# A change to a kernel

A Trainium2 kernel in Tile for eight cores. Each change is traced through the code before it is run; then its result is given, and at the end why.

## The inputs

From the reference program:

~~~python
kernel_name = 'mk_adj_preln_d4_adj_r2_9ab509'
~~~

The reference program's inputs, by name, type and shape, before any split over the cores:

~~~text
x: bfloat16 [128, 128, 256]
adj: bfloat16 [128, 128, 128]
L0_gnn_W1: bfloat16 [512, 256]
L0_gnn_b1: bfloat16 [512]
L0_gnn_gamma: bfloat16 [512]
L0_gnn_beta: bfloat16 [512]
L0_gnn_W2: bfloat16 [256, 512]
L0_gnn_b2: bfloat16 [256]
L1_gnn_W: bfloat16 [256, 256]
L1_gnn_b: bfloat16 [256]
L2_gnn_w: bfloat16 [256, 256]
L2_gnn_a: bfloat16 [256]
L3_gnn_W1: bfloat16 [256, 256]
L3_gnn_b1: bfloat16 [256]
L3_gnn_W2: bfloat16 [256, 256]
L3_gnn_b2: bfloat16 [256]
L3_gnn_W3: bfloat16 [256, 256]
L3_gnn_b3: bfloat16 [256]
~~~

## The kernel

This version passes the check below.

~~~python
from concourse import mybir
import concourse.bass as bass
from concourse.libnrt import PhysicalAddress, get_dma_mask_from_physical, logical_to_physical_core_id
A = mybir.AluOpType
F = mybir.ActivationFunctionType
E = mybir.EngineType
BF = mybir.dt.bfloat16
FP = mybir.dt.float32
G = 4
SIZES = (4, 4, 4, 2, 2)
NB = len(SIZES)
EPS = 1e-5
STAGGER = 3000.0
HOP = {"PE": 200.0, "DVE": 145.0, "ACT": 168.0, "POOL": 95.0, "SP": 0.0}
SLOTS = {"ps": 7, "r2": 30, "r1": 22, "r4": 6}
WINDOW, DENSE = 3000.0, 4200.0
def input_shard_spec():
    return {
        "x": (("core_a", "core_b", "hbm"), None, None),
        "adj": (("core_a", "core_b", "hbm"), None, None),
    }
class View:
    def __init__(self, buf, idx, post=()):
        self.buf, self.idx, self.post = buf, idx, post
        box = []
        idx = idx if isinstance(idx, tuple) else (idx,)
        for d, n in enumerate(buf.shape):
            s = idx[d] if d < len(idx) else slice(None)
            if isinstance(s, slice):
                lo, hi, _ = s.indices(n)
            else:
                lo, hi = s, s + 1
            box.append((lo, hi))
        self.box = box
        self.free = 1
        for lo, hi in box[1:]:
            self.free *= hi - lo
    def call(self, name, *a, **k):
        return View(self.buf, self.idx, (*self.post, (name, a, k)))
    def rearrange(self, *a, **k):
        return self.call("rearrange", *a, **k)
    def unsqueeze(self, *a):
        return self.call("unsqueeze", *a)
    def to_broadcast(self, *a):
        return self.call("to_broadcast", *a)
    def ap(self):
        ap = self.buf.real[self.idx]
        for name, a, k in self.post:
            ap = getattr(ap, name)(*a, **k)
        return ap
class Buf:
    def __init__(self, name, shape, dt, cls):
        self.name, self.shape, self.dt, self.cls = name, list(shape), dt, cls
        self.real = self.slot = None
        self.writes, self.reads = [], []
        self.users = 0
    def __getitem__(self, idx):
        return View(self, idx)
def overlap(a, b):
    return all(x[0] < y[1] and y[0] < x[1] for x, y in zip(a, b))
def resolve(x):
    if isinstance(x, View):
        return x.ap()
    return x
class Op:
    def __init__(self, n, alts, batch):
        self.n, self.alts, self.batch = n, alts, batch
        self.deps, self.succ = set(), []
        self.wbufs, self.bufs = [], []
        self.rank = 0.0
        self.cols = 0
class Plan:
    def __init__(self, tc, pools):
        self.tc, self.nc, self.pools = tc, tc.nc, pools
        self.ops = []
        self.batch = 0
        self.nps = 0
        self.lastload = None
    def eng(self, name):
        nc = self.nc
        return {"PE": nc.tensor, "DVE": nc.vector, "ACT": nc.scalar, "POOL": nc.gpsimd, "SP": nc.sync}[name]
    def cost(self, eng, meth, args, kw):
        views = [x for x in (*args, *kw.values()) if isinstance(x, View)]
        out = views[0]
        n = out.free
        ptrs = sum(1 for x in views[1:] if x.free == 1) if n > 1 else 0
        psum = any(x.buf.cls == "ps" for x in views)
        fp = any(x.buf.dt == FP and x.free > 1 for x in views) or psum
        if eng == "ACT":
            return (52 if psum else 95) + 0.83 * n + (0, 93, 185)[min(ptrs, 2)]
        if eng == "POOL":
            if A.pow in args:
                return 343 + 160 * n
            if meth == "memset":
                return 30 + 0.85 * n
            if ptrs:
                return 41 + 4.16 * n
            return 110 + 2.0 * n if n > 9 else 130
        if meth == "bn_stats":
            return 335
        if meth in ("bn_aggr", "reciprocal"):
            return 80
        if meth in ("scalar_tensor_tensor", "tensor_tensor_reduce"):
            return 69 + 1.04 * n + 60 * ptrs
        if meth == "tensor_copy" and psum and views[1].buf.dt == BF:
            return 69 + 0.6 * n
        if meth in ("tensor_scalar", "tensor_copy", "memset"):
            return 69 + (1.04 if fp else 0.26) * n + 60 * ptrs
        return 69 + (1.04 if fp else 0.52) * n
    def add(self, alts, reads, writes):
        op = Op(len(self.ops), alts, self.batch)
        for v in reads:
            for box, w in v.buf.writes:
                if overlap(box, v.box):
                    op.deps.add(w)
        for v in writes:
            for box, w in v.buf.writes:
                if overlap(box, v.box):
                    op.deps.add(w)
            for box, r in v.buf.reads:
                if overlap(box, v.box) and r is not op:
                    op.deps.add(r)
        op.deps.discard(op)
        for v in reads:
            v.buf.reads.append((v.box, op))
        for v in writes:
            v.buf.writes.append((v.box, op))
        op.wbufs = list({id(v.buf): v.buf for v in writes}.values())
        op.bufs = list({id(v.buf): v.buf for v in (*reads, *writes)}.values())
        for b in op.bufs:
            b.users += 1
        self.ops.append(op)
        return op
    def do(self, *alts):
        made = []
        for eng, meth, args, kw in alts:
            def emit(eng=eng, meth=meth, args=args, kw=kw):
                getattr(self.eng(eng), meth)(*[resolve(x) for x in args], **{k: resolve(x) for k, x in kw.items()})
            made.append((eng, self.cost(eng, meth, args, kw), emit))
        _, _, args, kw = alts[0]
        writes = [args[0]] + ([kw["accum_out"]] if "accum_out" in kw else [])
        reads = [x for x in (*args[1:], *[x for k, x in kw.items() if k != "accum_out"]) if isinstance(x, View)]
        return self.add(made, reads, writes)
    def load(self, eng, out, src, nbytes):
        def emit():
            self.eng(eng).dma_start(out=out.ap(), in_=src)
        op = self.add([(eng, 365.0 if eng == "SP" else 900.0, emit)], [], [out])
        op.dma = nbytes
        if self.lastload is not None:
            op.deps.add(self.lastload)
        self.lastload = op
        return op
    def order(self):
        ops = self.ops
        for op in ops:
            for d in sorted(op.deps, key=lambda d: d.n):
                d.succ.append(op)
        for op in reversed(ops):
            e, c, _ = op.alts[0]
            op.rank = c + HOP[e] + max((s.rank for s in op.succ), default=0.0)
        prio = lambda op: (STAGGER * op.batch - op.rank, op.n)
        left = {op: len(op.deps) for op in ops}
        ready = sorted([op for op in ops if not op.deps], key=prio)
        at = {op: 0.0 for op in ops}
        free = {e: 0.0 for e in HOP}
        slots = {c: {k: 0.0 for k in range(n)} for c, n in SLOTS.items()}
        users = {}
        end, out = {}, []
        dma_free = recv_free = 0.0
        now = 0.0
        stream, fills = [], 0
        pe_left = sum(1 for op in ops if op.alts[0][0] == "PE")
        while len(out) - fills < len(ops):
            picked = False
            for op in ready:
                if at[op] > now:
                    continue
                best = None
                for e, c, emit in op.alts:
                    f = max(now, free[e]) + c
                    if best is None or f < best[0]:
                        best = (f, e, c, emit)
                f, e, c, emit = best
                if free[e] > now:
                    continue
                need = [b for b in op.wbufs if b.cls in slots and b.slot is None]
                take, ok = [], True
                for b in need:
                    k = min((k for k, t in slots[b.cls].items() if t <= now and (b.cls, k) not in take), key=lambda k: slots[b.cls][k], default=None)
                    if k is None:
                        ok = False
                        break
                    take.append((b.cls, k))
                if not ok:
                    continue
                for b, (cls, k) in zip(need, take):
                    b.slot = k
                    slots[cls][k] = float("inf")
                op.emit = emit
                free[e] = now + c
                done = now + c
                if hasattr(op, "graphs"):
                    recv_free = max(recv_free, now + 1300) + 1250 * op.graphs
                    dma_free = max(dma_free + 1450 * op.graphs, recv_free + 500)
                    done = dma_free + 1500
                elif hasattr(op, "dma"):
                    dma_free = max(done + 700, dma_free) + op.dma / 360.0
                    done = dma_free + 900
                end[op] = done
                op.start, op.eng = now, e
                if e == "PE":
                    pe_left -= 1
                    stream.append((now, op.cols))
                out.append(op)
                ready.remove(op)
                for b in op.bufs:
                    b.users -= 1
                    b.last = max(getattr(b, "last", 0.0), done)
                    if not b.users and b.slot is not None:
                        slots[b.cls][b.slot] = b.last + 60
                for s in op.succ:
                    left[s] -= 1
                    at[s] = max(at[s], (now + c if hasattr(s, "dma") else done) + HOP[e])
                    if not left[s]:
                        ready.append(s)
                ready.sort(key=prio)
                picked = True
                break
            if not picked and pe_left and end.get(self.keep_op, now) + 150 < now and free["PE"] <= now:
                while stream and stream[0][0] < now - WINDOW:
                    stream.pop(0)
                if sum(n for _, n in stream) < DENSE:
                    f = Op(-1, [], 0)
                    f.emit, f.start, f.eng = self.keep_emit, now, "PE"
                    out.append(f)
                    stream.append((now, 256))
                    free["PE"] = now + 132.0
                    fills += 1
            if not picked:
                nxt = [at[op] for op in ready if at[op] > now] + [t for t in free.values() if t > now]
                nxt += [t for c in slots.values() for t in c.values() if now < t < float("inf")]
                assert nxt, "schedule is stuck"
                now = min(nxt)
        self.end = max(end.values())
        self.fills = fills
        return out
    def emit(self):
        for op in self.order():
            for b in op.wbufs:
                if b.real is None:
                    pool = self.pools["ps" if b.cls == "ps" else "cp" if b.cls == "c" else "sb"]
                    tag = f"{b.cls}.slot{b.slot}" if b.slot is not None else b.name
                    shape = b.shape
                    b.real = pool.tile(list(shape), b.dt, name=b.name, tag=tag, bufs=1)
            op.emit()
class K:
    def __init__(self, tc, ins, outs, pools):
        self.tc, self.ins, self.outs, self.nc = tc, ins, outs, tc.nc
        self.p = Plan(tc, pools)
        self.io = pools["io"]
        self.sink = pools["ps"].tile([128, 256], FP, name="sink", tag="sink", bufs=1)
    SMALL = ("adjn", "H", "HT", "dd", "HD", "A2", "A2s", "A1s", "ee", "AT", "ATs", "adjS", "adjT", "A1T")
    def c(self, shape, dt, name):
        return Buf(name, shape, dt, "c")
    def st(self, shape, dt, name):
        n = 2 if dt == BF else 4
        for s in shape[1:]:
            n *= s
        cls = {4096: "r4", 2048: "r2", 1024: "r1"}.get(n, "own")
        return Buf(name, shape, dt, cls)
    def pt(self, shape=(128, 512), dt=FP):
        self.p.nps += 1
        return Buf(f"p{self.p.nps}", shape, dt, "ps")
    def v(self, meth, *a, **k):
        return self.p.do(("DVE", meth, a, k))
    def a(self, *a, **k):
        return self.p.do(("ACT", "activation", a, k))
    def g(self, meth, *a, **k):
        return self.p.do(("POOL", meth, a, k))
    def copy(self, out, in_):
        return self.p.do(("ACT", "activation", (out, in_, F.Copy), {}), ("DVE", "tensor_copy", (out, in_), {}))
    def vg(self, meth, *a, **k):
        return self.p.do(("DVE", meth, a, k), ("POOL", meth, a, k))
    def relu_bias(self, out, in_, col):
        return self.p.do(("ACT", "activation", (out, in_, F.Relu), {"bias": col}), ("DVE", "tensor_scalar", (out, in_, col, 0.0, A.add, A.max), {}))
    def mm(self, groups):
        reads, writes, cost = [], [], 0.0
        for out, pairs in groups:
            writes.append(out)
            for l, r in pairs:
                reads += [l, r]
                cost += 0.515 * r.free if r.free > 8 else 25.0
        def emit():
            for out, pairs in groups:
                for i, (l, r) in enumerate(pairs):
                    self.nc.tensor.matmul(out.ap(), l.ap(), r.ap(), start=i == 0, stop=i == len(pairs) - 1)
        op = self.p.add([("PE", cost, emit)], reads, writes)
        op.cols = sum(r.free * (l.box[0][1] - l.box[0][0]) / 128 for _, pairs in groups for l, r in pairs)
        return op
    def tr(self, pairs, ident):
        def emit():
            for o, i in pairs:
                self.nc.tensor.transpose(o.ap(), i.ap(), ident.ap())
        op = self.p.add([("PE", 66.0 * len(pairs), emit)], [i for _, i in pairs] + [ident], [o for o, _ in pairs])
        op.cols = 128 * len(pairs)
        return op
    def consts(self):
        nc, ins, c = self.nc, self.ins, self.c
        v, g, mm, tr, pt = self.v, self.g, self.mm, self.tr, self.pt
        load = self.p.load
        self.ident = c([128, 128], BF, "ident")
        g("memset", self.ident[:, :], 1.0)
        idv = self.ident[:, :]
        self.p.add([("POOL", 240.0, lambda: nc.gpsimd.affine_select(
            out=idv.ap(), in_=idv.ap(), pattern=[[1, 128]], compare_op=A.is_equal, fill=0.0, base=0, channel_multiplier=-1))], [idv], [idv])
        self.ones = c([128, 128], BF, "ones")
        v("memset", self.ones[:, :], 1.0)
        self.one = self.ones[:, 0:1]
        junk = c([128, 256], BF, "junk")
        self.p.keep_op = v("memset", junk[:, :], 0.0)
        sink = Buf("sink", [128, 256], FP, "psx")
        sink.real = self.sink
        def keep():
            nc.tensor.matmul(sink.real[:, :], junk[:, 0:128].ap(), junk[:, :].ap(), start=True, stop=True)
        self.p.keep_emit = keep
        self.mhalf = c([128, G], FP, "mhalf")
        g("memset", self.mhalf[:, :], -0.5)
        warm = c([128, 1], FP, "warm")
        self.a(warm[:, :], self.one, F.Tanh)
        self.adjn, self.xn = [], []
        def batch_load(b):
            self.p.batch = b
            n, q0 = SIZES[b], sum(SIZES[:b])
            t = self.st([128, n, 128], BF, f"adjn{b}")
            load("SP", t[:, :, :], ins["adj"][q0:q0 + n].rearrange("g c e -> c g e"), n * 32768)
            self.adjn.append(t)
            t = self.st([128, n, 256], BF, f"xn{b}")
            load("SP", t[:, :, :], ins["x"][q0:q0 + n].rearrange("g c d -> c g d"), n * 65536)
            self.xn.append(t)
            self.p.batch = 0
        def wload(nm, k, d):
            t = c([128, k, d], BF, nm)
            load("SP", t[:, :, :], ins[nm][:, :].rearrange("(k p) d -> p k d", p=128), 128 * k * d * 2)
            return t
        def bload(nm, n):
            t = c([n, 256], BF, nm)
            load("SP", t[:, :], ins[nm][:].partition_broadcast(n), n * 512)
            return t
        batch_load(0)
        w1n = wload("L0_gnn_W1", 4, 256)
        batch_load(1)
        rows = c([16, 128], BF, "rows")
        for nm, lo, n in (("L0_gnn_b1", 0, 4), ("L0_gnn_gamma", 4, 4), ("L0_gnn_beta", 8, 4), ("L3_gnn_b1", 12, 2), ("L3_gnn_b2", 14, 2)):
            load("SP", rows[lo:lo + n, :], ins[nm][:].rearrange("(k p) -> k p", p=128), n * 256)
        w2n = wload("L0_gnn_W2", 2, 512)
        batch_load(2)
        b2b = bload("L0_gnn_b2", 9)
        for b in range(3, NB):
            batch_load(b)
        self.W_1 = wload("L1_gnn_W", 2, 256)
        b4 = bload("L1_gnn_b", 9)
        self.w_2 = wload("L2_gnn_w", 2, 256)
        ab = bload("L2_gnn_a", 128)
        self.W3 = [wload(f"L3_gnn_W{i}", 2, 256) for i in (1, 2, 3)]
        b3b = bload("L3_gnn_b3", 9)
        identf = c([128, 128], FP, "identf")
        v("tensor_copy", identf[:, :], self.ident[:, :])
        pr = pt([128, 16], BF)
        tr([(pr[:, :], rows[:, :])], self.ident[0:16, 0:16])
        cols = self.cols = c([128, 16], FP, "cols")
        v("tensor_copy", cols[:, :], pr[:, :])
        self.W1T = c([128, 2, 512], BF, "W1T")
        for dc in range(2):
            p = pt([128, 512], BF)
            tr([(p[:, hc * 128:(hc + 1) * 128], w1n[:, hc, dc * 128:(dc + 1) * 128]) for hc in range(4)], idv)
            self.copy(self.W1T[:, dc, :], p[:, :])
        W2T = self.st([128, 4, 256], BF, "W2T")
        for hp in range(2):
            p = pt([128, 2, 256], BF)
            tr([(p[:, k, oc * 128:(oc + 1) * 128], w2n[:, oc, (hp * 2 + k) * 128:(hp * 2 + k + 1) * 128]) for k in range(2) for oc in range(2)], idv)
            self.copy(W2T[:, hp * 2:hp * 2 + 2, :], p[:, :, :])
        gb = self.st([128, 4, 128], BF, "gb")
        bb = self.st([128, 4, 128], BF, "bb")
        for hc in range(4):
            v("tensor_scalar", gb[:, hc, :], self.ones[:, :], cols[:, 4 + hc:5 + hc], 1.0 / 512, A.mult, A.mult)
            v("tensor_scalar", bb[:, hc, :], self.ones[:, :], cols[:, 8 + hc:9 + hc], None, A.mult)
        p = pt([128, 2, 256])
        mm([(p[:, 0, :], [(gb[:, hc, :], W2T[:, hc, :]) for hc in range(4)])])
        mm([(p[:, 1, :], [(bb[:, hc, :], W2T[:, hc, :]) for hc in range(4)])])
        cm = self.st([128, 256], FP, "cm")
        self.copy(cm[:, :], p[:, 0, :])
        self.W2c = c([128, 4, 256], BF, "W2c")
        for hc in range(4):
            v("scalar_tensor_tensor", self.W2c[:, hc, :], W2T[:, hc, :], cols[:, 4 + hc:5 + hc], cm[:, :], A.mult, A.subtract)
        t8 = self.st([9, 256], FP, "t8")
        self.vg("tensor_scalar", t8[:, :], b2b[:, :], identf[0:9, 8:9], None, A.mult)
        self.selY = c([128, G, 256], BF, "selY")
        g("memset", self.selY[:, :, :], 0.0)
        for i in range(G):
            v("scalar_tensor_tensor", self.selY[0:9, i, :], p[0:9, 1, :], identf[0:9, 4 + i:5 + i], t8[:, :], A.mult, A.add)
        self.sel8 = c([128, G, 128], BF, "sel8")
        g("memset", self.sel8[:, :, :], 0.0)
        s2 = c([8, G], FP, "sel2")
        self.vg("tensor_tensor", s2[:, :], identf[0:8, 0:4], identf[0:8, 4:8], A.add)
        for i in range(G):
            self.vg("tensor_scalar", self.sel8[0:8, i, :], self.ones[0:8, :], s2[:, i:i + 1], None, A.mult)
        self.bsel = c([128, G, 256], BF, "bsel")
        g("memset", self.bsel[:, :, :], 0.0)
        for i in range(G):
            self.vg("tensor_scalar", self.bsel[0:9, i, :], b4[:, :], identf[0:9, i:i + 1], None, A.mult)
        self.selO = c([128, 256], BF, "selO")
        g("memset", self.selO[:, :], 0.0)
        self.vg("tensor_scalar", self.selO[0:9, :], b3b[:, :], identf[0:9, 8:9], None, A.mult)
        wac = c([128, 2], FP, "wac")
        for k in range(2):
            scr = self.st([128, 256], BF, f"wascr{k}")
            v("tensor_tensor_reduce", scr[:, :], self.w_2[:, k, :], ab[:, :], op0=A.mult, op1=A.add, scale=1.0, scalar=0.0, accum_out=wac[:, k:k + 1])
        hi = c([128, 2], BF, "wahi")
        lo = c([128, 2], BF, "walo")
        hif = c([128, 2], FP, "wahif")
        v("tensor_copy", hi[:, :], wac[:, :])
        v("tensor_copy", hif[:, :], hi[:, :])
        v("tensor_tensor", lo[:, :], wac[:, :], hif[:, :], A.subtract)
        self.wa = (hi, lo)
    def stats(self, b, tag, x, gs=range(G)):
        n = len(gs)
        s6 = self.st([128, n, 6], FP, f"{tag}s6{b}")
        mv = self.st([128, n, 2], FP, f"{tag}mv{b}")
        for i, gi in enumerate(gs):
            self.v("bn_stats", s6[:, i, :], x[:, gi, :])
            self.v("bn_aggr", mv[:, i, :], s6[:, i, :])
        ve = self.st([128, n], FP, f"{tag}ve{b}")
        self.v("tensor_scalar", ve[:, :], mv[:, :, 1], EPS, None, A.add)
        rs = self.st([128, n], FP, f"{tag}rs{b}")
        self.g("tensor_tensor", rs[:, :], ve[:, :], self.mhalf[:, 0:n], A.pow)
        return mv, rs
    def center(self, b, tag, x, mv, gs=range(G)):
        n = len(gs)
        h = self.st([128, n, 256], BF, f"{tag}h{b}")
        nm = self.st([128, n], FP, f"{tag}nm{b}")
        self.v("tensor_scalar", nm[:, :], mv[:, :, 0], -1.0, None, A.mult)
        for i, gi in enumerate(gs):
            self.p.do(("DVE", "tensor_scalar", (h[:, i, :], x[:, gi, :], nm[:, i:i + 1], 0.0, A.add, A.max), {}),
                      ("ACT", "activation", (h[:, i, :], x[:, gi, :], F.Relu), {"bias": nm[:, i:i + 1]}),
                      ("POOL", "tensor_scalar", (h[:, i, :], x[:, gi, :], nm[:, i:i + 1], 0.0, A.add, A.max), {}))
        return h
    def scaled(self, b, name, m, s, gs=range(G)):
        o = self.st([128, len(gs), 128], BF, f"{name}{b}")
        for i, gi in enumerate(gs):
            self.p.do(("DVE", "tensor_scalar", (o[:, i, :], m[:, gi, :], s[:, i:i + 1], None, A.mult), {}),
                      ("ACT", "activation", (o[:, i, :], m[:, gi, :], F.Copy), {"scale": s[:, i:i + 1]}),
                      ("POOL", "tensor_scalar", (o[:, i, :], m[:, gi, :], s[:, i:i + 1], None, A.mult), {}))
        return o
    def left(self, b, tag, h, adjm, n=G):
        aT = self.st([128, 2, n * 128], BF, f"{tag}aT{b}")
        step = 1 if n > 2 else 2
        for d0 in range(0, 2, step):
            p = self.pt([128, step, n * 128])
            for dc in range(d0, d0 + step):
                for i in range(n):
                    self.mm([(p[:, dc - d0, i * 128:(i + 1) * 128], [(h[:, i, dc * 128:(dc + 1) * 128], adjm[:, i, :])])])
            self.copy(aT[:, d0:d0 + step, :], p[:, :, :])
        return aT
    def support(self, b, tag, XT, W, n=G):
        sup = self.st([128, n, 256], BF, f"{tag}_{b}")
        for j in range(n // 2):
            p = self.pt([128, 2, 256])
            for k in range(2):
                i = 2 * j + k
                self.mm([(p[:, k, :], [(XT[:, hc, i * 128:(i + 1) * 128], W[:, hc, :]) for hc in range(2)])])
            self.copy(sup[:, 2 * j:2 * j + 2, :], p[:, :, :])
        return sup
    def l3(self, bn, x3, adjT, sdT, gs):
        n, mm, pt, st = len(gs), self.mm, self.pt, self.st
        step = 1 if n > 2 else 2
        mv, rs = self.stats(bn, "l3", x3, gs)
        h = self.center(bn, "l3", x3, mv, gs)
        adjS = self.scaled(bn, "adjS", adjT, rs, gs)
        aT = self.left(bn, "l3", h, adjS, n)
        XT = st([128, 2, n * 128], BF, f"XT{bn}")
        for h0 in range(0, 2, step):
            p = pt([128, step, n * 128])
            for hc in range(h0, h0 + step):
                mm([(p[:, hc - h0, :], [(self.W3[0][:, dc, hc * 128:(hc + 1) * 128], aT[:, dc, :]) for dc in range(2)])])
                self.relu_bias(XT[:, hc, :], p[:, hc - h0, :], self.cols[:, 12 + hc:13 + hc])
        sup = self.support(bn, "s2", XT, self.W3[1], n)
        XT = st([128, 2, n * 128], BF, f"XU{bn}")
        for h0 in range(0, 2, step):
            p = pt([128, step, n * 128])
            for hc in range(h0, h0 + step):
                for i, gi in enumerate(gs):
                    mm([(p[:, hc - h0, i * 128:(i + 1) * 128], [(sup[:, i, hc * 128:(hc + 1) * 128], adjT[:, gi, :])])])
                self.relu_bias(XT[:, hc, :], p[:, hc - h0, :], self.cols[:, 14 + hc:15 + hc])
        sup = self.support(bn, "s3", XT, self.W3[2], n)
        o = st([128, n, 256], BF, f"o{bn}")
        for j in range(n // 2):
            p = pt([128, 2, 256])
            for k in range(2):
                i = 2 * j + k
                mm([(p[:, k, :], [(sdT[:, :], self.selO[:, :]), (self.ident[:, :], x3[:, gs[i], :]), (adjT[:, gs[i], :], sup[:, i, :])])])
            self.copy(o[:, 2 * j:2 * j + 2, :], p[:, :, :])
        return o
    def batch(self, b):
        self.p.batch = b
        adjn, xn = self.adjn[b], self.xn[b]
        v, a, g, mm, pt, st = self.v, self.a, self.g, self.mm, self.pt, self.st
        one = self.one
        n = SIZES[b]
        q0 = sum(SIZES[:b])
        R = range(n)
        hs = 1 if n > 2 else 2
        p = pt([128, n * 128], BF)
        self.tr([(p[:, i * 128:(i + 1) * 128], adjn[:, i, :]) for i in R], self.ident[:, :])
        adjT = st([128, n, 128], BF, f"adjT{b}")
        self.copy(adjT[:, :, :].rearrange("p g n -> p (g n)"), p[:, :])
        H = st([128, n, 128], BF, f"H{b}")
        v("tensor_scalar", H[:, :, :], adjn[:, :, :], 0.0, None, A.not_equal)
        HT = st([128, n, 128], BF, f"HT{b}")
        v("tensor_scalar", HT[:, :, :], adjT[:, :, :], 0.0, None, A.not_equal)
        A1T = st([128, n, 128], BF, f"A1T{b}")
        self.vg("tensor_tensor", A1T[:, :, :], HT[:, :, :], self.ident[:, :].unsqueeze(1).to_broadcast([128, n, 128]), A.max)
        p = pt([128, 4 * n])
        mm([(p[:, i:i + 1], [(H[:, i, :], one)]) for i in R])
        mm([(p[:, n + i:n + i + 1], [(HT[:, i, :], adjT[:, i, 0:1])]) for i in R])
        mm([(p[:, 2 * n + i:2 * n + i + 1], [(A1T[:, i, :], one)]) for i in R])
        mm([(p[:, 3 * n + i:3 * n + i + 1], [(adjT[:, i, :], one)]) for i in R])
        sst = st([128, 4 * n], FP, f"sst{b}")
        v("tensor_copy", sst[:, :], p[:, :])
        rc = st([128, 2 * n], FP, f"rc{b}")
        v("tensor_scalar", rc[:, :], sst[:, 0:2 * n], 2e-38, None, A.max)
        rr = st([128, 2 * n], FP, f"rr{b}")
        v("reciprocal", rr[:, :], rc[:, :])
        Dn = st([128, n], FP, f"Dn{b}")
        v("scalar_tensor_tensor", Dn[:, :], sst[:, n:2 * n], 0.0, rr[:, n:2 * n], A.is_gt, A.mult)
        dinv = st([128, n], FP, f"dinv{b}")
        g("tensor_tensor", dinv[:, :], sst[:, 2 * n:3 * n], self.mhalf[:, 0:n], A.pow)
        sdq = st([128, 9], BF, f"sdq{b}")
        g("memset", sdq[:, :], 1.0)
        self.vg("tensor_tensor", sdq[:, 0:n], sst[:, 2 * n:3 * n], dinv[:, :], A.mult)
        dd = st([128, n, 128], BF, f"dd{b}")
        for i in R:
            self.vg("tensor_scalar", dd[:, i, :], self.ident[:, :], Dn[:, i:i + 1], None, A.mult)
        p = pt([128, n, 128])
        for i in R:
            mm([(p[:, i, :], [(H[:, i, :], dd[:, i, :])])])
        HD = st([128, n, 128], BF, f"HD{b}")
        for i in R:
            self.p.do(("ACT", "activation", (HD[:, i, :], p[:, i, :], F.Copy), {"scale": rr[:, i:i + 1]}),
                      ("DVE", "tensor_scalar", (HD[:, i, :], p[:, i, :], rr[:, i:i + 1], None, A.mult), {}))
        p = pt([128, n * 128])
        for i in R:
            mm([(p[:, i * 128:(i + 1) * 128], [(HT[:, i, :], HD[:, i, :])])])
        A2 = st([128, n, 128], BF, f"A2{b}")
        self.copy(A2[:, :, :].rearrange("p g n -> p (g n)"), p[:, :])
        p = pt([128, n])
        mm([(p[:, i:i + 1], [(A2[:, i, :], one)]) for i in R])
        v("tensor_copy", sdq[:, 4:4 + n], p[:, :])
        p = pt([9, 128])
        mm([(p[:, :], [(sdq[:, :], self.ident[:, :])])])
        sdT = st([128, 128], BF, f"sdT{b}")
        g("memset", sdT[:, :], 0.0)
        self.copy(sdT[0:9, :], p[:, :])
        mv, rs = self.stats(b, "l0", xn, R)
        nm = st([128, n], FP, f"nm0{b}")
        v("scalar_tensor_tensor", nm[:, :], mv[:, :, 0], -1.0, rs[:, :], A.mult, A.mult)
        h = st([128, n, 256], BF, f"l0h{b}")
        for i in R:
            a(h[:, i, :], xn[:, i, :], F.Relu, bias=nm[:, i:i + 1], scale=rs[:, i:i + 1])
        aT = self.left(b, "l0", h, A2, n)
        rT = st([128, 4, n * 128], BF, f"rT{b}")
        sq = st([128, 4, n * 128], BF, f"sq{b}")
        for h0 in range(0, 4, hs):
            p = pt([128, hs, n * 128])
            for hc in range(h0, h0 + hs):
                mm([(p[:, hc - h0, :], [(self.W1T[:, dc, hc * 128:(hc + 1) * 128], aT[:, dc, :]) for dc in range(2)])])
                self.relu_bias(rT[:, hc, :], p[:, hc - h0, :], self.cols[:, hc:hc + 1])
            args = (sq[:, h0:h0 + hs, :], rT[:, h0:h0 + hs, :], rT[:, h0:h0 + hs, :], A.mult)
            self.p.do(("DVE", "tensor_tensor", args, {}), ("POOL", "tensor_tensor", args, {}), ("ACT", "activation", (*args[:2], F.Square), {}))
        ps = pt([128, 2 * n])
        mm([(ps[:, i:i + 1], [(rT[:, hc, i * 128:(i + 1) * 128], one) for hc in range(4)]) for i in R])
        mm([(ps[:, n + i:n + i + 1], [(sq[:, hc, i * 128:(i + 1) * 128], one) for hc in range(4)]) for i in R])
        ms = st([128, 2 * n], FP, f"ms{b}")
        v("tensor_scalar", ms[:, :], ps[:, :], 1.0 / 512, None, A.mult)
        z = st([128, n, 256], BF, f"z{b}")
        for j in range(n // 2):
            p = pt([128, 2, 256])
            for k in range(2):
                i = 2 * j + k
                mm([(p[:, k, :], [(rT[:, hc, i * 128:(i + 1) * 128], self.W2c[:, hc, :]) for hc in range(4)])])
            self.copy(z[:, 2 * j:2 * j + 2, :], p[:, :, :])
        m2 = st([128, n], FP, f"m2{b}")
        v("tensor_tensor", m2[:, :], ms[:, 0:n], ms[:, 0:n], A.mult)
        va = st([128, n], FP, f"va{b}")
        v("tensor_tensor", va[:, :], ms[:, n:2 * n], m2[:, :], A.subtract)
        vb = st([128, n], FP, f"vb{b}")
        v("tensor_scalar", vb[:, :], va[:, :], 0.0, EPS, A.max, A.add)
        rs2 = st([128, n], FP, f"rs2{b}")
        g("tensor_tensor", rs2[:, :], vb[:, :], self.mhalf[:, 0:n], A.pow)
        A2s = self.scaled(b, "A2s", A2, rs2, R)
        x1 = st([128, n, 256], BF, f"x1{b}")
        for j in range(n // 2):
            p = pt([128, 2, 256])
            for k in range(2):
                i = 2 * j + k
                idn = self.ident[:, :]
                mm([(p[:, k, :], [(sdT[:, :], self.selY[:, i, :]), (idn, xn[:, i, :]), (idn, h[:, i, :]), (A2s[:, i, :], z[:, i, :])])])
            self.copy(x1[:, 2 * j:2 * j + 2, :], p[:, :, :])
        mv, rs = self.stats(b, "l1", x1, R)
        rx = st([128, n], FP, f"rx{b}")
        self.vg("tensor_tensor", rx[:, :], rs[:, :], dinv[:, :], A.mult)
        h = self.center(b, "l1", x1, mv, R)
        A1s = self.scaled(b, "A1s", A1T, rx, R)
        aT = self.left(b, "l1", h, A1s, n)
        th = st([128, n, 256], BF, f"th{b}")
        x2 = st([128, n, 256], BF, f"x2{b}")
        for j in range(n // 2):
            p = pt([128, 2, 256])
            for k in range(2):
                i = 2 * j + k
                mm([(p[:, k, :], [(sdT[:, :], self.bsel[:, i, :])] + [(aT[:, dc, i * 128:(i + 1) * 128], self.W_1[:, dc, :]) for dc in range(2)])])
                a(th[:, i, :], p[:, k, :], F.Tanh, scale=dinv[:, i:i + 1])
            self.vg("tensor_tensor", x2[:, 2 * j:2 * j + 2, :], x1[:, 2 * j:2 * j + 2, :], th[:, 2 * j:2 * j + 2, :], A.add)
        mv, rs = self.stats(b, "l2", x2, R)
        h = self.center(b, "l2", x2, mv, R)
        hT = st([128, 2, n * 128], BF, f"hT{b}")
        for d0 in range(0, 2, hs):
            p = pt([128, hs, n * 128], BF)
            for dc in range(d0, d0 + hs):
                for i in R:
                    self.tr([(p[:, dc - d0, i * 128:(i + 1) * 128], h[:, i, dc * 128:(dc + 1) * 128])], self.ident[:, :])
            self.copy(hT[:, d0:d0 + hs, :], p[:, :, :])
        p = pt([128, n])
        mm([(p[:, i:i + 1], [(hT[:, dc, i * 128:(i + 1) * 128], w[:, dc:dc + 1]) for dc in range(2) for w in self.wa]) for i in R])
        sf = st([128, n], FP, f"sf{b}")
        v("tensor_tensor", sf[:, :], p[:, :], rs[:, :], A.mult)
        hw = st([128, n, 256], BF, f"hw{b}")
        for j in range(n // 2):
            p = pt([128, 2, 256])
            for k in range(2):
                i = 2 * j + k
                mm([(p[:, k, :], [(hT[:, dc, i * 128:(i + 1) * 128], self.w_2[:, dc, :]) for dc in range(2)])])
                self.p.do(("ACT", "activation", (hw[:, i, :], p[:, k, :], F.Copy), {"scale": rs[:, i:i + 1]}),
                          ("DVE", "tensor_scalar", (hw[:, i, :], p[:, k, :], rs[:, i:i + 1], None, A.mult), {}))
        s8 = st([128, 8], BF, f"s8{b}")
        if n < G:
            g("memset", s8[:, :], 0.0)
        v("tensor_copy", s8[:, 0:n], sf[:, :])
        v("tensor_tensor", s8[:, 4:4 + n], sf[:, :], s8[:, 0:n], A.subtract)
        p = pt([8, 128])
        mm([(p[:, :], [(s8[:, :], self.ident[:, :])])])
        sT = st([128, 128], BF, f"sT{b}")
        g("memset", sT[:, :], 0.0)
        self.copy(sT[0:8, :], p[:, :])
        p = pt([128, n, 128])
        for i in R:
            mm([(p[:, i, :], [(self.sel8[:, i, :], sT[:, :]), (sT[:, :], self.sel8[:, i, :])])])
        tt = st([128, n, 128], FP, f"tt{b}")
        a(tt[:, :, :], p[:, :, :], F.Tanh, scale=0.125)
        uu = st([128, n, 128], FP, f"uu{b}")
        v("scalar_tensor_tensor", uu[:, :, :], tt[:, :, :], 0.1, tt[:, :, :], A.mult, A.max)
        ee = st([128, n, 128], BF, f"ee{b}")
        a(ee[:, :, :], uu[:, :, :], F.Exp, scale=8.0)
        AT = st([128, n, 128], BF, f"AT{b}")
        self.vg("tensor_tensor", AT[:, :, :], ee[:, :, :], adjT[:, :, :], A.mult)
        p = pt([128, n])
        mm([(p[:, i:i + 1], [(AT[:, i, :], one)]) for i in R])
        r1 = st([128, n], FP, f"r1{b}")
        v("reciprocal", r1[:, :], p[:, :])
        ra = st([128, n], FP, f"ra{b}")
        v("tensor_tensor", ra[:, :], r1[:, :], sst[:, 3 * n:4 * n], A.mult)
        x3 = st([128, n, 256], BF, f"x3{b}")
        for j in range(n // 2):
            p = pt([128, 2, 256])
            for k in range(2):
                i = 2 * j + k
                mm([(p[:, k, :], [(AT[:, i, :], hw[:, i, :])])])
                v("scalar_tensor_tensor", x3[:, i, :], p[:, k, :], ra[:, i:i + 1], x2[:, i, :], A.mult, A.add)
        o = self.l3(f"{b}", x3, adjT, sdT, R)
        op = self.p.add([("POOL", 300.0, lambda: self.gather(b, o))], [o[:, :, :]], [])
        op.graphs = n
    def open_gather(self):
        self.lands = [self.io.tile([128, 7, n * 256], BF, name=f"land{k}") for k, (_, n) in enumerate(self.parts)]
        self.coll = self.tc.collective(replica_groups=[list(range(8))], shared_outs=[t[:] for t in self.lands], sems=7 * len(self.parts))
        return self.coll
    def gather(self, part, o):
        tc, nc, cc, land = self.tc, self.nc, self.cc, self.lands[part]
        q0, n = self.parts[part]
        sems = cc.sems[7 * part:7 * part + 7]
        o = o.real
        of = o[:].rearrange("p g d -> p (g d)")
        ov = self.outs[0][:, :, :].rearrange("(r q) c d -> c r q d", r=8)[:, :, q0:q0 + n, :]
        for arm in tc.SwitchCoreId([E.Pool, E.SP], n=512):
            rank = arm.logical % 8
            first = arm.logical - rank
            phys = [logical_to_physical_core_id(first + r, arm.node_id_4, trn_type="TRN2") for r in range(8)]
            masks = [get_dma_mask_from_physical(p, phys[0]) for p in phys]
            if rank:
                pa = PhysicalAddress.from_phys(phys[0], node_id=arm.node_id_4)
                cc.remote_dma(land[:, rank - 1, :], of, remote_sem=sems[rank - 1], pid=pa.pnc, routing_id=pa.rid, dma_engine_mask=masks[rank])
            else:
                nc.sync.dma_start(out=ov[:, 0], in_=o[:])
                if not self.entered:
                    cc.wait_entry_barrier(synchronizes=[land[:]])
                near = sorted(range(1, 8), key=lambda r: -bin(masks[r]).count("1"))
                for r in near:
                    cc.wait_inc(sems[r - 1], bin(masks[r]).count("1"), acquire=[land[:, r - 1, :]])
                    nc.sync.dma_start(out=ov[:, r], in_=land[:, r - 1, :].rearrange("p (g d) -> p g d", g=n))
        self.entered = True
def kernel(tc, ins, outs):
    with (
        tc.sbuf_pool(name="cp", bufs=1) as cp,
        tc.sbuf_pool(name="io", bufs=1) as io,
        tc.sbuf_pool(name="sb", bufs=1) as sb,
        tc.tile_pool(name="ps", bufs=1, space=bass.MemoryType.PSUM) as ps,
    ):
        k = K(tc, ins, outs, {"cp": cp, "io": io, "sb": sb, "ps": ps})
        k.entered = False
        k.parts = [(sum(SIZES[:b]), SIZES[b]) for b in range(NB)]
        k.consts()
        for b in range(NB):
            k.batch(b)
        with k.open_gather() as k.cc, tc.manual_schedule():
            k.p.emit()
~~~

## The check

Each version is built for the chip and then run in the instruction-level simulator with its race detector on. The run must end, and the outputs must be finite and agree with the reference within bounds. A version can fail by a data race, a semaphore race, a deadlock, NaN or inf, wrong values, a read of memory that it has not written, or a refusal by the build. The simulator fills memory that was never written with NaN and refuses most reads of bytes that still belong to an earlier tile. Tile gives a tile its slot at its first write; tiles of one tag take their slots in the order in which the code first writes them, while other ready work may be reordered; a deadlock over slots is found when the kernel is built.

## Change 1, to the kernel above

~~~diff
--- before.py
+++ after.py
@@ -10,10 +10,10 @@
 SIZES = (4, 4, 4, 2, 2)
 NB = len(SIZES)
 EPS = 1e-5
-STAGGER = 3000.0
+STAGGER = 4000.0
 HOP = {"PE": 200.0, "DVE": 145.0, "ACT": 168.0, "POOL": 95.0, "SP": 0.0}
 SLOTS = {"ps": 7, "r2": 30, "r1": 22, "r4": 6}
-WINDOW, DENSE = 3000.0, 4200.0
+WINDOW, DENSE = 3000.0, 4800.0
 def input_shard_spec():
     return {
         "x": (("core_a", "core_b", "hbm"), None, None),
@@ -233,8 +233,8 @@
                     f = Op(-1, [], 0)
                     f.emit, f.start, f.eng = self.keep_emit, now, "PE"
                     out.append(f)
-                    stream.append((now, 256))
-                    free["PE"] = now + 132.0
+                    stream.append((now, 128))
+                    free["PE"] = now + 66.0
                     fills += 1
             if not picked:
                 nxt = [at[op] for op in ready if at[op] > now] + [t for t in free.values() if t > now]
~~~

### Trace

1. The hunks in order.
 - `STAGGER` goes from 3000.0 to 4000.0. It is read only in `prio = lambda op: (STAGGER * op.batch - op.rank, op.n)`.
 - `DENSE` goes from 4200.0 to 4800.0. It is read only in `if sum(n for _, n in stream) < DENSE`.
 - The filler's accounting goes from `(now, 256)` and 132.0 to `(now, 128)` and 66.0. The emitted instruction in `keep()` is not in the diff. No buffer shape, tag, semaphore or index changes directly; the emission order and the slot choices can.

2. Does the filler still match its bookkeeping? `keep()` still issues `matmul(sink.real[:, :], junk[:, 0:128].ap(), junk[:, :].ap(), start=True, stop=True)`, a moving operand of 256 columns into `sink` [128, 256] FP, 1024 bytes, within one 2 KiB bank. The model now counts it as 128 columns and 66 ns. That is a mismatch of cost only: `free["PE"]` is a modelled time, and no wait is derived from it. Shapes stay legal.

3. Can the filler loop run without end? The condition is `not picked and pe_left and ... free["PE"] <= now` with the stream sum below 4800. After a fill, `free["PE"] = now + 66`, so `nxt` contains a time above `now` and `now` advances. In a 3000 ns window, fills every 66 ns give at most about 45 * 128 = 5760 columns, so the threshold of 4800 is reached after 38 fills. Before, 4200 / 256 took 17 fills. During PE-idle spans the number of fillers more than doubles. While `pe_left` is positive, real ops still advance with time, since the pick loop runs before the fill test. The loop ends when `len(out) - fills` reaches `len(ops)`.

4. Could a filler mask a stuck schedule? The assert `assert nxt, "schedule is stuck"` needs an empty list; with fillers, `free["PE"]` keeps it nonempty until the density cap is reached. Once the window ages out, fills could recur if time still advanced, but at the cap the next step finds `nxt` empty if nothing else is pending, and the assert fires. So a stuck plan would stop the build rather than loop forever.

5. Can the new order exhaust slots? PSUM has 7 `ps` slots plus `sink`, 8 banks. Slots go to the first write in priority order; an op is skipped when no slot is free, and others proceed. A hold-and-wait needs many batches with partly used buffers. Raising the stagger pushes batch b back by 1000*b, so batch 4 lies 16000 behind instead of 12000. Older batches gain priority and overlap shrinks, which lowers live `r2` (30), `r1` (22) and `r4` (6) counts at a time. Per batch, r4 holds `rT` and `sq` at n = 4: 128 partitions by 4*512*2 = 4096 bytes each; three batches could hold 6. `W2T` is 4*256*2 = 2048, in `r2`. The exact peak cannot be formed by hand, but the direction is toward fewer live tiles.

6. Does the emitted order respect slot reuse? A slot frees only when `b.users` is zero, meaning every user has been appended to `out`, and the next owner is picked at a time at least `b.last + 60`. Thus all accesses of the old tile are emitted before the first write of the new one. Tile then adds the waits between the tiles sharing `f"{b.cls}.slot{b.slot}"`. Modelled times being wrong therefore costs time, not order.

7. Is `junk` written before the first filler? `end.get(self.keep_op, now) + 150 < now` is false until the memset has been picked, since the default gives `now + 150 < now`. The memset is thus appended earlier in `out`. `sink` is written only by PE and never read; its own bank is shared with no other tag, so no collision arises.

8. Does the gather order across cores stay consistent? The Python plan is the same for all cores, so every core emits gathers in one order. `self.entered` is set by whichever gather is emitted first, and `sems[7 * part:7 * part + 7]` are separate per part. If batch 3 were emitted before batch 2, the barrier would still sit in the first one; its `synchronizes=[land[:]]` names that part's land only. Greater stagger makes gathers more likely in order 0 to 4, so that first gather remains part 0.

9. Space: `cp` and own tiles are unchanged; slot tags used cannot exceed `SLOTS`. A slot tag has a fixed byte class, so the tile size per tag is the same. Values do not change with order, apart from which engine alternative rounds a copy or a scale, all fp32 internal and bf16 out.

10. Weighing: the riskiest effect is a slot stall in the new order, answered by less batch overlap and by freeing only on `if not b.users`. More fillers only load PE. A pass is forecast.

Verdict before the run: it passes the check (chance of passing: 93 in 100).

### Result

The version was refused by the build.

~~~text
AssertionError: tensor_tensor on nc.gpsimd: max with in0 dt.bfloat16, in1 dt.bfloat16 and out dt.bfloat16 has no Pool-engine datapath: with a floating-point out the Pool engine runs only pow, or add, subtract and mult on floating-point inputs (neuron-cc: NCC_IBIR766 "the Pool engine only supports pow/add/subtract/mult for float TensorTensor", or NCC_IXCG966 / NCC_IXCG083 when in0 is a 32- or 64-bit integer); use nc.vector.tensor_tensor
~~~

## Trying a fix

The message names a `tensor_tensor` with `max` on `nc.gpsimd`, all three operands bfloat16. Only the `A1T` line, `self.vg("tensor_tensor", A1T...` with `A.max`, fits. `vg` offers DVE and POOL, and `order()` takes the earlier modelled finish. At n = 4 the costs are 335 and 1134, a gap no DVE op covers. At n = 2 they are 202 and 622, so more than 420 left on DVE picks POOL; a 512-column PSUM copy lasts 601. Such a coincidence likely came from the new `STAGGER`, the filler numbers or both, since they move the modelled times. A repair must keep this `tensor_tensor` with `max` off POOL whatever the order. The other Pool `tensor_tensor` calls use add, mult or pow. Restoring the constants would leave the illegal alternative in place.

~~~diff
--- before.py
+++ after.py
@@ -519,5 +519,5 @@
         v("tensor_scalar", HT[:, :, :], adjT[:, :, :], 0.0, None, A.not_equal)
         A1T = st([128, n, 128], BF, f"A1T{b}")
-        self.vg("tensor_tensor", A1T[:, :, :], HT[:, :, :], self.ident[:, :].unsqueeze(1).to_broadcast([128, n, 128]), A.max)
+        v("tensor_tensor", A1T[:, :, :], HT[:, :, :], self.ident[:, :].unsqueeze(1).to_broadcast([128, n, 128]), A.max)
         p = pt([128, 4 * n])
         mm([(p[:, i:i + 1], [(H[:, i, :], one)]) for i in R])
~~~

With `v`, DVE is the only alternative, so no order can send `max` to Pool; operands, dependencies and rank stay the same. The new risk is that the modelled order shifts again and reaches another rare alternative or a slot stall. The `A.max` in `center` is a `tensor_scalar` whose Pool cost is about 1106, against at most about 856 through DVE, so Pool is not chosen there. The remaining choices are add and mult. A pass is likely. Chance of passing: 88 in 100.

The patched version passed the check.

The run confirms that taking POOL away from `A1T` lets the version with the new constants pass; it does not show which hunk moved the pick, and the patched version was not run on a chip. The patch cures the fault. It gives up only the choice of Pool for `A1T` and keeps every line of the change. `vg` still checks no ALU op, so another floating-point `tensor_tensor` with `max` through it could meet the same refusal.

## Why change 1 failed

The rule comes from the message: a `tensor_tensor` with a floating-point output runs on Pool only as pow, or as add, subtract or mult on floating-point inputs. `vg` applies no such rule, and `order()` picks by modelled finish alone.

Before the change the same illegal alternative stood in the plan. Only the schedule protected it, by keeping every `A1T` operation on DVE. The refused one is in batch 3 or 4, the two with n = 2; which of them is not shown.

On a chip. The build refuses this version, so no program exists and nothing reaches a chip.

The trace in hindsight. Step 1 said that "the emission order and the slot choices can" change and left out the third result of `order()`, the engine. Step 9 came closest: values do not change "apart from which engine alternative rounds a copy or a scale". It assumed that every alternative is a legal instruction, and no step listed the `vg` calls by ALU op. Its "all fp32 internal and bf16 out" is also false about the outputs: `cm`, `t8`, `sel2` and `rx` are fp32 buffers written by operations with engine alternatives. The operations with alternatives also include adds and the max, not only copies and scales. Step 9 is also false that the tile size per tag is the same: the `ps` tiles differ in shape and bytes, from `[128, n]` FP to `[128, 2, 256]` FP. Nothing follows from that here, since each PSUM tile is padded to one bank.

Such a list shows one odd `tensor_tensor`, and the cost lines then show at which batch size Pool can win it. The closing step's "More fillers only load PE" is also too narrow, since filler times move `now` and the PE completions on which the DVE choices depend. The patched version makes the engine of `A1T` independent of all those times.

The counts in step 3 (38 and 17 fills) recount correctly.

To carry over. When a change can move the order or the modelled times of a build-time scheduler that picks among engine alternatives, even if it alters only constants, check every alternative for legality on its engine, since the new order may emit one that no passing build has emitted.
